# Ordering of the predicated slot picks on the Vector engine within each chunk of the edge-grouping phase

A Trainium2 kernel in raw Bass, reviewed for correctness before it was run.

## The reference

~~~python
import numpy as np
import jax
import jax.numpy as jnp
def _softmax(x, axis=-1):
    return jax.nn.softmax(x, axis=axis)
def _gelu(x):
    return jax.nn.gelu(x, approximate=True)
def _silu(x):
    return jax.nn.silu(x)
def _sigmoid(x):
    return jax.nn.sigmoid(x)
def _layernorm(x, axis=-1, eps=1e-05):
    m = jnp.mean(x, axis=axis, keepdims=True)
    v = jnp.var(x, axis=axis, keepdims=True)
    return (x - m) / jnp.sqrt(v + eps)
def _scatter_add(tgt, idx, src, axis=0):
    return tgt.at[idx].add(src)
def _segment_sum(src, seg, n):
    return jax.ops.segment_sum(src, seg, n)
kernel_name = 'mk_gnn_preln_d2_gnn_r8_896af3'
def setup_inputs(seed: int=0):
    np.random.seed(seed)
    _w = jnp.asarray
    def _rec_inputs():
        import jax
        import jax.numpy as jnp
        _gk = jax.random.key(seed)
        x = -8.776e-05 + 1 * jax.random.normal(jax.random.fold_in(_gk, 1), (1250, 512), jnp.float32)
        _s = jax.random.randint(jax.random.fold_in(_gk, 2), (20000,), 0, 1250, jnp.int32)
        _d = jax.random.randint(jax.random.fold_in(_gk, 3), (20000,), 0, 1250, jnp.int32)
        _loop = jnp.arange(1250, dtype=jnp.int32)
        src = jnp.concatenate([_s, _d, _loop])
        dst = jnp.concatenate([_d, _s, _loop])
        _o = jnp.argsort(dst, stable=True)
        src = src[_o]
        dst = dst[_o]
        edge_weight = jax.random.uniform(jax.random.fold_in(_gk, 13), (41250,), jnp.float32, 0.0, 0.999998)
        return (x, src, dst, edge_weight)
    x, src, dst, edge_weight = _rec_inputs()
    def _L0_gnn_setup():
        import jax, jax.numpy as jnp
        import numpy as np
        N_NODES = 1250
        N_EDGES = 20000
        D_FEAT = 512
        OUT_CH = 512
        key = jax.random.key(seed)
        k1, k2, k3, k4 = jax.random.split(key, 4)
        x = jax.random.normal(k1, (N_NODES, D_FEAT), dtype=jnp.float32)
        edge_index = jax.random.randint(k2, (N_EDGES, 2), 0, N_NODES, dtype=jnp.int64)
        W = jax.random.normal(k3, (OUT_CH, 2 * D_FEAT), dtype=jnp.float32) / np.sqrt(2 * D_FEAT)
        b = jax.random.normal(k4, (OUT_CH,), dtype=jnp.float32) * 0.01
        return {'x': x, 'edge_index': edge_index, 'num_local_nodes': N_NODES, 'W': W, 'b': b}
    _L0_gnn_all = _L0_gnn_setup()
    _L0_gnn_in = {k: v for k, v in _L0_gnn_all.items() if k in ('W', 'b')}
    del _L0_gnn_all
    def _L1_gnn_setup():
        import jax, jax.numpy as jnp
        import numpy as np
        N_NODES = 12500
        N_EDGES = 50000
        IN_FT = 512
        OUT_FT = 512
        key = jax.random.key(seed)
        k_feat, k_ei, k_ew, k_w, k_a = jax.random.split(key, 5)
        feat = jax.random.normal(k_feat, (N_NODES, IN_FT), dtype=jnp.float32)
        edge_index = jax.random.randint(k_ei, (2, N_EDGES), 0, N_NODES, dtype=jnp.int64)
        edge_weight = jax.random.uniform(k_ew, (N_EDGES,), dtype=jnp.float32)
        bound = float(np.sqrt(6.0 / (IN_FT + OUT_FT)))
        W = jax.random.uniform(k_w, (OUT_FT, IN_FT), dtype=jnp.float32, minval=-bound, maxval=bound)
        alpha = jnp.array(0.25, dtype=jnp.float32)
        return {'feat': feat, 'edge_index': edge_index, 'edge_weight': edge_weight, 'num_nodes': N_NODES, 'W': W, 'alpha': alpha}
    _L1_gnn_all = _L1_gnn_setup()
    _L1_gnn_in = {k: v for k, v in _L1_gnn_all.items() if k in ('W', 'alpha')}
    del _L1_gnn_all
    return {'x': x, 'src': src, 'dst': dst, 'edge_weight': edge_weight, 'L0_gnn_W': _L0_gnn_in['W'], 'L0_gnn_b': _L0_gnn_in['b'], 'L1_gnn_W': _L1_gnn_in['W'], 'L1_gnn_alpha': _L1_gnn_in['alpha']}
def reference(x, src, dst, edge_weight, L0_gnn_W, L0_gnn_b, L1_gnn_W, L1_gnn_alpha):
    import jax
    import jax.numpy as jnp
    def _L0_gnn_ref(x, edge_index, num_local_nodes, W, b):
        import jax, jax.numpy as jnp
        import numpy as np
        N_NODES = 1250
        N_EDGES = 20000
        D_FEAT = 512
        OUT_CH = 512
        src = edge_index[:, 0]
        tgt = edge_index[:, 1]
        x_i = x[src]
        x_j = x[tgt]
        x_ij = jnp.concatenate([x_i, x_j], axis=1)
        m_ij = jax.nn.relu(x_ij @ W.T + b)
        out = jax.ops.segment_sum(m_ij, src, num_segments=num_local_nodes)
        return out
    def _L1_gnn_ref(feat, edge_index, edge_weight, num_nodes, W, alpha):
        import jax, jax.numpy as jnp
        import numpy as np
        N_NODES = 12500
        N_EDGES = 50000
        IN_FT = 512
        OUT_FT = 512
        h = jnp.einsum('ni,oi->no', feat, W)
        row, col = (edge_index[0], edge_index[1])
        msgs = h[row] * edge_weight[:, None]
        out = jax.ops.segment_sum(msgs, col, num_segments=num_nodes)
        return jnp.where(out >= 0, out, alpha * out)
    edge_index = jnp.stack([src, dst])
    edge_index_t = jnp.stack([src, dst], axis=1)
    h = jnp.maximum(_layernorm(x, axis=-1), 0.0)
    x = x + _L0_gnn_ref(h, edge_index_t, 1250, L0_gnn_W, L0_gnn_b)
    h = jnp.maximum(_layernorm(x, axis=-1), 0.0)
    x = x + _L1_gnn_ref(h, edge_index, edge_weight, 1250, L1_gnn_W, L1_gnn_alpha)
    return x
_drawn_inputs = setup_inputs
def setup_inputs(seed=0):
    import zlib
    import numpy as np
    out = dict(_drawn_inputs(seed))
    spreads = {}
    factors = {'L0_gnn_b': 3.811}
    for name, (base, spread) in spreads.items():
        noise = np.random.default_rng([zlib.crc32(name.encode()), seed]).standard_normal(out[name].shape)
        drawn = base * np.exp(spread * noise) if base else spread * noise
        out[name] = jnp.asarray(drawn.astype(out[name].dtype))
    for name, factor in factors.items():
        out[name] = (out[name] * factor).astype(out[name].dtype)
    return out
~~~

## The kernel before

This version failed with a data race:

~~~text
RaceCondition: Single-core race (core 0)
WRITE(planes) without proper synchronization with prior op WRITE(planes) which is DVE instruction #65, but this WRITE is only synchronized with DVE instructions through #63.
Prior Instruction I-787 : DVE CopyPredicated wait:S[prefixed]>=1 out=[dt.float32@planes_set:[[462, 125], [1, 462]]] in=[dt.uint16@hot_set:[[6600, 125], [1, 462]], dt.float32@psum1_set+2048:[[4096, 125], [1, 462]]]  update:S[picked]++1
Current Instruction I-789 : DVE CopyPredicated wait:S[prefixed]>=2 out=[dt.float32@planes_set:[[462, 125], [1, 462]]] in=[dt.uint16@hot_set+462:[[6600, 125], [1, 462]], dt.float32@psum1_set+2560:[[4096, 125], [1, 462]]]  update:S[picked]++1
~~~

Parts that the change does not touch are left out, as marked.

~~~python
from contextlib import ExitStack
import concourse.bass as bass
from concourse import mybir
ALU = mybir.AluOpType
ACT = mybir.ActivationFunctionType
AX = mybir.AxisListType
F32 = mybir.dt.float32
F32R = mybir.dt.float32r
BF16 = mybir.dt.bfloat16
F16 = mybir.dt.float16
I32 = mybir.dt.int32
U16 = mybir.dt.uint16
P = 128
N = 1250
D = 512
E = 41250
BN = 125
NBLK = N // BN
NBKT = NBLK * NBLK
EROWS = 125
ECOLS = E // EROWS
TILE = 128
GRP = 4
PAIR = 2
MAXT = (E + (TILE - 1) * NBKT) // TILE + NBLK * (PAIR - 1)
NGRP = -(-MAXT // GRP)
NT = NGRP * GRP
TABLE_FIELDS = 2
FIELDS = 4
W_AT, CODE_AT = 0, 1
PIECES = 3
PIECE_AT = 1
RING = 4
CHUNK = 66
NCHUNK = ECOLS // CHUNK
PICK = 7
NPICK = -(-NBKT // PICK)
HCOLS = 11
KIND = "DADAV" * (CHUNK // 5) + "D" * (CHUNK % 5)
DMA_AT = [c for c in range(CHUNK) if KIND[c] == "D"]
PE_AT = [c for c in range(CHUNK) if KIND[c] != "D"]
NPE = len(PE_AT)
ACT_BEFORE = [sum(KIND[c] == "A" for c in PE_AT[:i]) for i in range(NPE + 1)]
DVE_BEFORE = [sum(KIND[c] == "V" for c in PE_AT[:i]) for i in range(NPE + 1)]
OUTSTANDING = 16
UNROLL = 4
KC = D // P
OHW = BN + 1
MAGIC = 12582912.0
EPS = 1e-5
SHIFT_S = 64
IN_RANGE = "the offsets come from counts of started blocks and buckets, 1 to 10 or 100 by construction"
assert EROWS * ECOLS == E and NCHUNK * CHUNK == ECOLS and ECOLS % HCOLS == 0 and CHUNK % 2 == 0
assert 2 * NCHUNK == NBLK and (NGRP - 4) % UNROLL == 0 and UNROLL % 2 == 0
def build(nc, x, src, dst, edge_weight, w0, b0, w1, alpha, out):
    table_dram = nc.dram_tensor("edge_table", [P * NT, TABLE_FIELDS], F32).ap()
    with ExitStack() as top:
        def sb(name, shape, dt, scope=top, side="left"):
            return scope.enter_context(nc.sbuf_tensor(name, shape, dt, side=side))
        def sem(name):
            return top.enter_context(nc.semaphore(name))
        S = sb("S", [P, NBLK, D], F32)
# ... lines 63 to 107 left out
        with ExitStack() as scope:
# ... lines 109 to 139 left out
            planes = sb1("planes", [EROWS, PICK, CHUNK], F32)
            slot = sb1("slot", [EROWS, CHUNK], F32)
            slot_tmp = sb1("slot_tmp", [EROWS, 2, CHUNK], F32)
            tile_no = sb1("tile_no", [EROWS, ECOLS], F32)
            lane = sb1("lane", [EROWS, ECOLS], F32)
            row_no = sb1("row_no", [EROWS, ECOLS], I32)
            bkt_small = sb1("bkt_small", [NBKT, 8], F32)
            w0T = [sb1(f"w0T_{part}", [P, 2 * KC, D], F32R) for part in ("hi", "lo")]
            bias_r = [sb1(f"bias_{part}", [1, D], F32R) for part in ("hi", "lo")]
            n_bkt, t1, t2, t3, src_start, col_base, dst_coef, all_one = (bkt_small[:, i:i + 1] for i in range(8))
            h1 = sb1("h1", [BN, D], F32)
            h1T = [sb1(f"h1T_{part}", [P, KC, BN + 1], F32R) for part in ("hi", "lo")]
            sums = sb1("sums", [BN, 3, NBLK], F32)
            psum = scope.enter_context(nc.psum_tensor("psum1", [P, 8, 512], F32))
            code_ps = psum[:, 0, 0:NT]
            weight_ps = psum[:, 1, 0:NT]
            hist_ps = psum[0:HCOLS * NBLK, 0, 0:HCOLS * NBLK]
            total_ps = psum[0:EROWS, 1, 0:NBKT]
            base_col_ps = psum[0:NBKT, 1, 128:129]
            HALF = CHUNK // 2
            count_ps = psum[0:NBLK, 2:4, 0:HALF * NBLK]
            turn_ps = psum[:, 6, 0:KC * BN].rearrange("p (c n) -> p c n", c=KC)
            AB_BANK = (7, 6)
            edges_in = sem("edges_in")
            weight_in = sem("weight_in")
            x_in = sem("x_in")
            w_loaded = sem("w_loaded")
            small_in = sem("small_in")
            consts = sem("consts")
            dconst = sem("dconst")
            pool_own = sem("pool_own")
            cleared = sem("cleared")
            cleared_dram = sem("cleared_dram")
            vstep = sem("vstep")
            blk_ready = sem("blk_ready")
            local_ready = sem("local_ready")
            fields_ready = sem("fields_ready")
            code_ready = sem("code_ready")
            digits_ready = sem("digits_ready")
            grouped = sem("grouped")
            hist_done = sem("hist_done")
            spread_done = sem("spread_done")
            totals = sem("totals")
            base_ready = sem("base_ready")
            base_col = sem("base_col")
            base_out = sem("base_out")
            table_coef = sem("table_coef")
            started_ready = sem("started_ready")
            tables_ps = sem("tables_ps")
            tables_out = sem("tables_out")
            counted = sem("counted")
            count_out = sem("count_out")
            scan_step = sem("scan_step")
            base_rows = sem("base_rows")
            rows_in = sem("rows_in")
            hot_made = sem("hot_made")
            prefixed = sem("prefixed")
            picked = sem("picked")
            slot_math = sem("slot_math")
            slots_ready = sem("slots_ready")
            col_hot = sem("col_hot")
            act_pieces = sem("act_pieces")
            dve_pieces = sem("dve_pieces")
            placed = sem("placed")
            scattered = sem("scattered")
            table_in = sem("table_in")
            weights_ready = sem("weights_ready")
            act_own = sem("act_own")
            std_ready = sem("std_ready")
            rstd_ready = sem("rstd_ready")
            w_ps = sem("w_ps")
            w_full = sem("w_full")
            w_hi = sem("w_hi")
            w_lo = sem("w_lo")
            h_ready = sem("h_ready")
            h_ps = sem("h_ps")
            hT_hi = sem("hT_hi")
            hT_lo = sem("hT_lo")
            ab_ps = sem("ab_ps")
            ab_hi_out = sem("ab_hi_out")
            ab_low = sem("ab_low")
            ab_out = sem("ab_out")
            with nc.Block() as block:
                @block.sync
                def _(sp):
                    sp.dma_start(src_i[:], src.rearrange("(p c) -> p c", p=EROWS)).then_inc(edges_in, 16)
                    sp.dma_start(dst_i[:], dst.rearrange("(p c) -> p c", p=EROWS)).then_inc(edges_in, 16)
                    sp.dma_start(weight[:], edge_weight.rearrange("(p c) -> p c", p=EROWS)).then_inc(weight_in, 16)
                    sp.dma_start(w_in[:], w0.rearrange("(o p) i -> p o i", p=P)).then_inc(w_loaded, 16)
                    sp.dma_start(bias_row[:], b0.rearrange("(a d) -> a d", a=1)).then_inc(small_in, 16)
                    sp.dma_start(alpha_t[:], alpha.rearrange("(a d) -> a d", a=1).to_broadcast([P, 1])).then_inc(small_in, 16)
                    sp.dma_start(S[0:BN], x.rearrange("(b p) d -> p b d", p=BN)).then_inc(x_in, 16)
                    sp.wait_ge(cleared, 1)
                    sp.dma_start(table_dram.rearrange("(p t) f -> p (t f)", p=P),
                                 zeros.rearrange("p t f -> p (t f)")).then_inc(cleared_dram, 16)
                    for k in range(NCHUNK):
                        sp.wait_ge(base_rows, 2 * k + 2)
                        for r, part in enumerate((base_hi, base_lo)):
                            sp.dma_start(hot[EROWS + r:EROWS + r + 1].rearrange("p (s d) c -> p s (d c)", s=NBLK),
                                         part.rearrange("s d c -> s (d c)")).then_inc(rows_in, 16)
                    sp.wait_ge(scattered, 16 * len(DMA_AT) * NCHUNK)
                    sp.wait_ge(slots_ready, NCHUNK)
                    sp.dma_start(raw.rearrange("p t f -> p (t f)"),
                                 table_dram.rearrange("(p t) f -> p (t f)", p=P)).then_inc(table_in, 16)
                    sp.wait_ge(table_in, 16)
                    sp.wait_ge(small_in, 32)
                @block.gpsimd
                def _(pool):
                    steps = [0]
                    def own(ins):
                        steps[0] += 1
                        ins.then_inc(pool_own, 1)
                        pool.wait_ge(pool_own, steps[0])
                    pool.iota(iota[:], [[1, NT]], base=0, channel_multiplier=0,
                              allow_small_or_imprecise_dtypes=True).then_inc(consts, 1)
                    own(pool.memset(ones[:], 1.0))
                    pool.affine_select(out=ident[:], in_=ones[:], compare_op=ALU.is_equal, fill=0.0, base=0,
                                       pattern=[[-1, P]], channel_multiplier=1).then_inc(consts, 1)
                    own(pool.affine_select(out=before[:], in_=ones[:], compare_op=ALU.is_gt, fill=0.0, base=0,
                                           pattern=[[1, P]], channel_multiplier=-1))
                    pool.affine_select(out=before[:], in_=before[:], compare_op=ALU.is_gt, fill=1.0, base=EROWS,
                                       pattern=[[0, P]], channel_multiplier=-1).then_inc(consts, 1)
                    pool.memset(zeros[:], 0.0).then_inc(cleared, 1)
                    own(pool.memset(keep[:], 1.0))
                    pool.memset(keep[:, :, 0], 0.0).then_inc(consts, 1)
                    own(pool.iota(n_bkt, [[0, 1]], base=0, channel_multiplier=1,
                                  allow_small_or_imprecise_dtypes=True))
                    pool.iota(minus_no[:], [[0, 1]], base=-1, channel_multiplier=-1,
                              allow_small_or_imprecise_dtypes=True).then_inc(consts, 1)
                    pool.wait_ge(blk_ready, 1)
                    own(pool.tensor_scalar(local[:], blk[:], -float(BN), None, ALU.mult))
                    own(pool.tensor_tensor(local[:], local[:], node_f[:], ALU.add))
                    own(pool.tensor_scalar(local[:, 0, :], local[:, 0, :], float(TILE), float(SHIFT_S * TILE + 1), ALU.mult, ALU.add))
                    pool.tensor_tensor(local[:, 0, :], local[:, 0, :], local[:, 1, :], ALU.add).then_inc(local_ready, 1)
                    pool.wait_ge(weight_in, 16)
                    own(pool.tensor_copy(fields[:, :, W_AT], weight[:]))
                    own(pool.tensor_copy(fields[:].bitcast(F32R)[:, :, CODE_AT + 1], weight[:]))
                    pool.tensor_tensor(fields[:, :, CODE_AT + 2], weight[:], fields[:, :, CODE_AT + 1],
                                       ALU.subtract).then_inc(fields_ready, 1)
                    for i in range(2 * KC):
                        pool.wait_ge(w_full, i + 1)
                        pool.tensor_tensor(w0T[1][:, i, :], w0T_full[i % 2][:], w0T[0][:, i, :].bitcast(F32),
                                           ALU.subtract).then_inc(w_lo, 1)
                    pool.wait_ge(small_in, 32)
                    own(pool.tensor_copy(bias_r[0][:], bias_row[:]))
                    own(pool.tensor_tensor(bias_r[1][:], bias_row[:], bias_r[0][:].bitcast(F32), ALU.subtract))
                    pool.tensor_copy(ones_r[:], ones[0:1, :]).then_inc(w_lo, 1)
                    own(pool.memset(all_one, 1.0))
                    own(pool.tensor_scalar(t1, n_bkt, -(NBLK - 1) / 2, 1.0 / NBLK, ALU.add, ALU.mult))
                    own(pool.tensor_scalar(t2, t1, MAGIC, None, ALU.add))
                    own(pool.tensor_scalar(t3, t2, -MAGIC, -float(NBLK), ALU.add, ALU.mult))
                    own(pool.tensor_tensor(t1, n_bkt, t3, ALU.add))
                    own(pool.tensor_scalar(t2, t1, -1.0, 1.0, ALU.mult, ALU.add))
                    own(pool.tensor_scalar(src_start, t2, 0.0, None, ALU.max))
                    pool.tensor_scalar(dst_coef, src_start, -float(NBLK), 1.0, ALU.mult, ALU.add).then_inc(table_coef, 1)
                    pool.wait_ge(cleared_dram, 16)
                    pool.wait_ge(code_ready, 1)
                    n = 0
                    for k in range(NCHUNK):
                        pool.wait_ge(slots_ready, k + 1)
                        for at in DMA_AT:
                            c = k * CHUNK + at
                            if n >= OUTSTANDING:
                                pool.wait_ge(scattered, 16 * (n - OUTSTANDING + 1))
                            pool.indirect_dma_start(
                                table_dram[:, :], bass.IndirectOffsetOnAxis(ap=row_no[:, c:c + 1], axis=0),
                                fields[:, c, 0:TABLE_FIELDS], None).then_inc(scattered, 16)
                            n += 1
                    pool.wait_ge(weights_ready, 1)
                    own(pool.tensor_copy(weight_h[:], weight_all))
                    pool.tensor_tensor(weight_l[:], weight_all, weight_h[:].bitcast(F32), ALU.subtract)
                @block.vector
                def _(dve):
                    steps = [0]
                    def own(ins):
                        steps[0] += 1
                        ins.then_inc(vstep, 1)
                        dve.wait_ge(vstep, steps[0])
                    def hot_of_block(k, s):
                        cols = slice(k * CHUNK, (k + 1) * CHUNK)
                        dve.tensor_tensor(hot[0:EROWS, s * NBLK:(s + 1) * NBLK, :], dig_d[:, :, cols],
                                          dig_s[:, s, cols].unsqueeze(1).to_broadcast([EROWS, NBLK, CHUNK]),
                                          ALU.mult).then_inc(hot_made, 1)
                    def bases(k):
                        dve.wait_ge(count_out, k + 1)
                        if k > 0:
                            own(dve.tensor_copy(counts[:, :, 0], base[:, :, CHUNK]))
                        dve.tensor_tensor_scan(base.rearrange("s d c -> s (d c)"), keep.rearrange("s d c -> s (d c)"),
                                               counts.rearrange("s d c -> s (d c)"), 0.0, ALU.mult,
                                               ALU.add).then_inc(scan_step, 1)
                        if k > 0:
                            dve.wait_ge(rows_in, 32 * k)
                        dve.wait_ge(scan_step, k + 1)
                        dve.tensor_copy(base_hi[:], base[:, :, 0:CHUNK]).then_inc(base_rows, 1)
                        dve.wait_ge(base_rows, 2 * k + 1)
                        dve.tensor_tensor(base_lo[:], base[:, :, 0:CHUNK], base_hi[:], ALU.subtract).then_inc(base_rows, 1)
                    def pick(k, g):
                        n = k * NPICK + g
                        nb = min(PICK, NBKT - g * PICK)
                        dve.wait_ge(prefixed, n + 1)
                        dve.copy_predicated(planes[:, 0:nb, :].rearrange("p b c -> p (b c)"),
                                            hot[0:EROWS, g * PICK:g * PICK + nb, :].rearrange("p b c -> p (b c)").bitcast(U16),
                                            psum[0:EROWS, 4 + n % 2, 0:nb * CHUNK]).then_inc(picked, 1)
                    def slots(k):
                        cols = slice(k * CHUNK, (k + 1) * CHUNK)
                        whole, shifted = slot_tmp[:, 0, :], slot_tmp[:, 1, :]
                        dve.wait_ge(picked, (k + 1) * NPICK)
                        dve.tensor_reduce(slot[:], planes.rearrange("p b c -> p c b"), AX.X, ALU.add).then_inc(slot_math, 1)
                        dve.wait_ge(slot_math, k * 5 + 1)
                        dve.tensor_scalar(whole, slot[:], -(TILE - 1) / 2, 1.0 / TILE, ALU.add, ALU.mult).then_inc(slot_math, 1)
                        dve.wait_ge(slot_math, k * 5 + 2)
                        dve.tensor_scalar(shifted, whole, MAGIC, None, ALU.add).then_inc(slot_math, 1)
                        dve.wait_ge(slot_math, k * 5 + 3)
                        dve.tensor_scalar(tile_no[:, cols], shifted, -MAGIC, None, ALU.add).then_inc(slot_math, 1)
                        dve.wait_ge(slot_math, k * 5 + 4)
                        dve.scalar_tensor_tensor(out=lane[:, cols], in0=tile_no[:, cols], scalar=-float(TILE), in1=slot[:],
                                                 op0=ALU.mult, op1=ALU.add).then_inc(slot_math, 1)
                        dve.wait_ge(slot_math, k * 5 + 5)
                        dve.scalar_tensor_tensor(out=row_no[:, cols], in0=lane[:, cols], scalar=float(NT),
                                                 in1=tile_no[:, cols], op0=ALU.mult, op1=ALU.add).then_inc(slots_ready, 1)
                    def column(k, i):
                        q = k * NPE + i
                        r = q % RING
                        c = k * CHUNK + PE_AT[i]
                        if q >= RING:
                            dve.wait_ge(placed, q - RING + 1)
                        dve.tensor_scalar(hot_tile[r][:], iota[0:EROWS, :], tile_no[:, c:c + 1], None, ALU.is_equal)
                        if KIND[PE_AT[i]] == "A":
                            dve.tensor_scalar(hot_lane[r][:], iota_h[:], lane[:, c:c + 1], None,
                                              ALU.is_equal).then_inc(col_hot, 1)
                        else:
                            shape = [EROWS, PIECES, TILE]
                            dve.scalar_tensor_tensor(out=lane_piece[r][:], in0=iota[0:EROWS, 0:TILE].unsqueeze(1).to_broadcast(shape),
                                                     scalar=lane[:, c:c + 1],
                                                     in1=fields[:, c, PIECE_AT:PIECE_AT + PIECES].unsqueeze(2).to_broadcast(shape),
                                                     op0=ALU.is_equal, op1=ALU.mult).then_inc(dve_pieces, 1)
                    def low_of_h(b):
                        dve.wait_ge(hT_hi, b + 1)
                        dve.tensor_tensor(h1T[1][:, :, 0:BN], turn_ps, h1T[0][:, :, 0:BN].bitcast(F32),
                                          ALU.subtract).then_inc(hT_lo, 1)
                    dve.memset(eps_t[:], EPS).then_inc(dconst, 1)
                    own(dve.memset(ones_row[:], 1.0))
                    dve.wait_ge(edges_in, 32)
                    own(dve.tensor_copy(node_f[:, 0, :], src_i[:]))
                    own(dve.tensor_copy(node_f[:, 1, :], dst_i[:]))
                    own(dve.tensor_scalar(blk_a[:], node_f[:], -(BN - 1) / 2, 1.0 / BN, ALU.add, ALU.mult))
                    own(dve.tensor_scalar(blk_a[:], blk_a[:], MAGIC, None, ALU.add))
                    dve.tensor_scalar(blk[:], blk_a[:], -MAGIC, None, ALU.add).then_inc(blk_ready, 1)
                    dve.wait_ge(blk_ready, 1)
                    for f, digit in enumerate((dig_s, dig_d)):
                        for v in range(NBLK):
                            dve.tensor_scalar(digit[:, v, :], blk[:, f, :], float(v), None, ALU.is_equal).then_inc(digits_ready, 1)
                    dve.wait_ge(consts, 2)
                    by = ident[0:HCOLS * NBLK, 0:HCOLS * NBLK].rearrange("p (s c) -> p s c", s=NBLK)
                    dve.tensor_reduce(same_col[:], by.rearrange("p s c -> p c s"), AX.X, ALU.add).then_inc(dconst, 1)
                    dve.tensor_reduce(same_blk[:], by, AX.X, ALU.add).then_inc(dconst, 1)
                    dve.wait_ge(digits_ready, 2 * NBLK)
                    for s in range(5):
                        hot_of_block(0, s)
                    dve.wait_ge(dconst, 3)
                    dve.wait_ge(hist_done, 1)
                    shape = [HCOLS * NBLK, NBLK, HCOLS]
                    own(dve.tensor_tensor(masked[:], hist_ps.rearrange("p (d c) -> p d c", d=NBLK),
                                          same_col[:].unsqueeze(1).to_broadcast(shape), ALU.mult))
                    own(dve.tensor_reduce(by_col[:], masked[:], AX.X, ALU.add))
                    shape = [HCOLS * NBLK, NBLK, NBLK]
                    dve.tensor_tensor(spread_sum[:], same_blk[:].unsqueeze(2).to_broadcast(shape),
                                      by_col[:].unsqueeze(1).to_broadcast(shape), ALU.mult).then_inc(spread_done, 1)
                    for s in range(5, NBLK):
                        hot_of_block(0, s)
                    dve.tensor_copy(iota_h[:], iota[0:EROWS, 0:P])
                    dve.memset(planes[:], 0.0)
                    dve.wait_ge(totals, 1)
                    own(dve.tensor_scalar(zt[:], total_ps, (TILE - 1) / 2, 1.0 / TILE, ALU.add, ALU.mult))
                    own(dve.tensor_scalar(tiles_to[:], zt[:], MAGIC, None, ALU.add))
                    own(dve.tensor_scalar(tiles_of[:], tiles_to[:], -MAGIC, None, ALU.add))
                    in_blk, pair_a, pair_b, pair_to, start = (blk_small[:, k, :] for k in range(5))
                    own(dve.tensor_reduce(in_blk, tiles_of.rearrange("p (s d) -> p s d", s=NBLK), AX.X, ALU.add))
                    own(dve.tensor_scalar(pair_a, in_blk, (PAIR - 1) / 2, 1.0 / PAIR, ALU.add, ALU.mult))
                    own(dve.tensor_scalar(pair_b, pair_a, MAGIC, None, ALU.add))
                    own(dve.tensor_scalar(pair_a, pair_b, -MAGIC, None, ALU.add))
                    own(dve.tensor_tensor_scan(pair_to, ones_row[:, 0:NBLK], pair_a, 0.0, ALU.mult, ALU.add))
                    own(dve.tensor_tensor(pair_b, pair_to, pair_a, ALU.subtract))
                    own(dve.tensor_tensor_scan(tiles_to[:], ones_row[:], tiles_of[:], 0.0, ALU.mult, ALU.add))
                    own(dve.tensor_tensor(zt[:], tiles_to[:], tiles_of[:], ALU.subtract))
                    first_of_blk = zt.rearrange("p (s d) -> p s d", s=NBLK)[:, :, 0]
                    own(dve.scalar_tensor_tensor(out=start, in0=pair_b, scalar=float(PAIR), in1=first_of_blk,
                                                 op0=ALU.mult, op1=ALU.subtract))
                    by_blk = tile_base.rearrange("p (s d) -> p s d", s=NBLK)
                    dve.tensor_tensor(by_blk, zt.rearrange("p (s d) -> p s d", s=NBLK),
                                      start.unsqueeze(2).to_broadcast([EROWS, NBLK, NBLK]), ALU.add).then_inc(base_ready, 1)
                    dve.wait_ge(base_ready, 1)
                    own(dve.tensor_tensor(own_base[:], by_blk[0:NBLK],
                                          ident[0:NBLK, 0:NBLK].unsqueeze(2).to_broadcast([NBLK, NBLK, NBLK]), ALU.mult))
                    own(dve.tensor_reduce(blk_small[0:NBLK, 5, :], own_base.rearrange("p s d -> p d s"), AX.X, ALU.add))
                    own(dve.tensor_scalar(counts[:, :, 0], blk_small[0:NBLK, 5, :], float(TILE), None, ALU.mult))
                    dve.wait_ge(consts, 5)
                    bases(0)
                    dve.wait_ge(local_ready, 1)
                    dve.tensor_scalar(fields[:].bitcast(I32)[:, :, CODE_AT], local[:, 0, :], 65536.0, None,
                                      ALU.mult).then_inc(code_ready, 1)
                    for g in range(NPICK):
                        pick(0, g)
                    slots(0)
                    dve.wait_ge(base_col, 1)
                    dve.tensor_copy(col_base, base_col_ps).then_inc(base_out, 1)
                    dve.wait_ge(code_ready, 1)
                    dve.wait_ge(fields_ready, 1)
                    dve.wait_ge(slots_ready, 1)
                    for k in range(NCHUNK):
                        for i in range(NPE):
                            column(k, i)
                            if k == 0 and i == 1:
                                dve.wait_ge(std_ready, 1)
                                dve.reciprocal(rstd[0:BN, :], sums[:, 2, :]).then_inc(rstd_ready, 1)
                                dve.wait_ge(rstd_ready, 1)
                                dve.tensor_tensor(shift[0:BN, :], neg_mean[0:BN, :], rstd[0:BN, :], ALU.mult).then_inc(rstd_ready, 1)
                            if i == 10:
                                low_of_h(2 * k)
                            if i == 29:
                                low_of_h(2 * k + 1)
                            if k + 1 < NCHUNK:
                                if i < NBLK:
                                    hot_of_block(k + 1, i)
                                if i == NBLK:
                                    dve.memset(planes[:], 0.0)
                                if i == NBLK + 1:
                                    bases(k + 1)
                                if 16 <= i < 16 + NPICK:
                                    pick(k + 1, i - 16)
                                if i == 32:
                                    slots(k + 1)
                                    dve.wait_ge(slots_ready, k + 2)
                            elif i == 0:
                                dve.wait_ge(base_out, 1)
                                dve.tensor_scalar(started[:], iota[0:NBKT, :], col_base, None, ALU.is_ge).then_inc(started_ready, 1)
                    dve.wait_ge(placed, NCHUNK * NPE)
                    dve.wait_ge(table_in, 16)
                    dve.tensor_tensor(weight_all, weight_all, weight_ps, ALU.add).then_inc(weights_ready, 1)
                    own(dve.tensor_tensor(code[:], raw[:, :, CODE_AT], code_ps, ALU.add))
                    own(dve.tensor_scalar(local_d[:], code[:].bitcast(I32), 1.0 / 65536.0, None, ALU.mult))
                    own(dve.tensor_scalar(local_s[:], local_d[:], -(TILE - 1) / 2, 1.0 / TILE, ALU.add, ALU.mult))
                    own(dve.tensor_scalar(local_s[:], local_s[:], MAGIC, None, ALU.add))
                    own(dve.tensor_scalar(local_s[:], local_s[:], -MAGIC, None, ALU.add))
                    own(dve.scalar_tensor_tensor(out=local_d[:], in0=local_s[:], scalar=-float(TILE), in1=local_d[:],
                                                 op0=ALU.mult, op1=ALU.add))
                    own(dve.tensor_scalar(local_s[:], local_s[:], -float(SHIFT_S - 1), 0.0, ALU.add, ALU.max))
                @block.tensor
                def _(pe):
                    def count(k, cols):
                        for c in cols:
                            if c == 0 and k > 0:
                                pe.wait_ge(count_out, k)
                            at = k * CHUNK + c
                            mm = pe.matmul(count_ps[:, c // HALF, (c % HALF) * NBLK:(c % HALF + 1) * NBLK],
                                           dig_s[:, :, at], dig_d[:, :, at], start=True, stop=True)
                        if CHUNK - 1 in cols:
                            mm.then_inc(counted, 1)
                    def prefix(k, g):
                        n = k * NPICK + g
                        nb = min(PICK, NBKT - g * PICK)
                        if g == 0:
                            pe.wait_ge(hot_made, (k + 1) * NBLK)
                            pe.wait_ge(rows_in, 32 * (k + 1))
                        if n >= 2:
                            pe.wait_ge(picked, n - 1)
                        pe.matmul(psum[0:EROWS, 4 + n % 2, 0:nb * CHUNK], before_b[0:EROWS + 2, 0:EROWS],
                                  hot[:, g * PICK:g * PICK + nb, :].rearrange("p b c -> p (b c)"),
                                  start=True, stop=True).then_inc(prefixed, 1)
                    def place(k, i):
                        q = k * NPE + i
                        r = q % RING
                        if KIND[PE_AT[i]] == "A":
                            pe.wait_ge(act_pieces, k * ACT_BEFORE[NPE] + ACT_BEFORE[i] + 1)
                        else:
                            pe.wait_ge(dve_pieces, k * DVE_BEFORE[NPE] + DVE_BEFORE[i] + 1)
                        for f in range(PIECES):
                            mm = pe.matmul(code_ps if f == 0 else weight_ps, lane_piece[r][:, f, :], hot_tile[r][:],
                                           start=(q == 0 and f < 2), stop=True, skip_group_check=True)
                        mm.then_inc(placed, 1)
                    def turn_w(i):
                        if i >= 2:
                            pe.wait_ge(w_full, i - 1)
                        for o in range(KC):
                            mm = pe.transpose(psum[:, 6 + i % 2, o * P:(o + 1) * P], w_in[:, o, i * P:(i + 1) * P], ident[:])
                        mm.then_inc(w_ps, 1)
                    def turn_h(b):
                        pe.wait_ge(h_ready, b + 1)
                        if b >= 1:
                            pe.wait_ge(ab_out, 2 * b)
                        for c in range(KC):
                            mm = pe.transpose(psum[:, 6, c * BN:(c + 1) * BN], h1[:, c * P:(c + 1) * P], ident[0:BN, 0:BN])
                        mm.then_inc(h_ps, 1)
                    def product(b, m):
                        pe.wait_ge(hT_lo, b + 1)
                        if b >= 1 and m == 0:
                            pe.wait_ge(ab_out, 2 * b - 1)
                        ps = psum[0:BN, AB_BANK[m], :]
                        if m == 0:
                            pe.matmul(ps, ones_r[:, 0:BN], bias_r[0][:], start=True, stop=False)
                            pe.matmul(ps, ones_r[:, 0:BN], bias_r[1][:], start=False, stop=False)
# ... lines 541 to 687 left out
        M = sb("M", [BN, NBKT, BN], F32, scope_m)
# ... lines 689 to 700 left out
        edge_ps = [psum_scope.enter_context(nc.psum_tensor(f"edge_ps{k}", [P, D], F32)) for k in range(GRP)]
        spread_ps = psum_scope.enter_context(nc.psum_tensor("spread_ps", [BN, GRP * P], F32))
        node_ps = [psum_scope.enter_context(nc.psum_tensor(f"node_ps{k}", [BN, D], F32)) for k in range(2)]
        m_ps = psum_scope.enter_context(nc.psum_tensor("m_ps", [BN, PAIR, 2, OHW], F32))
# ... lines 705 to 956 left out
        with ExitStack() as tail:
            def sb3(name, shape, dt):
                return sb(name, shape, dt, tail, "right")
            G = [sb3(f"G_{part}", [BN, NBLK, D], F32R) for part in ("hi", "lo")]
# ... lines 961 to 970 left out
            psum = tail.enter_context(nc.psum_tensor("psum3", [P, 8, 512], F32))
# ... lines 972 to 992 left out
            BATCHES = ((0, 2), (2, NBLK))
# ... lines 994 to 1153 left out
_INS = ['x', 'src', 'dst', 'edge_weight', 'L0_gnn_W', 'L0_gnn_b', 'L1_gnn_W', 'L1_gnn_alpha']
def kernel(**inputs):
# ... lines 1156 to 1161 left out
    for name in _INS:
        a = _np.ascontiguousarray(inputs[name])
        arrays[f"in_{name}_dram"] = a
        args.append(nc.dram_tensor(f"in_{name}_dram", a.shape, _mybir.dt.from_np(a.dtype), kind="ExternalInput").ap())
    out = nc.dram_tensor("out_dram", (N, D), F32, kind="ExternalOutput").ap()
# ... lines 1167 to 1170 left out
~~~

## The change

Each chunk of 66 edge columns gets its table slots from 15 prefix matmuls, each covering up to seven of the 100 buckets. The Vector engine copies every edge's own prefix value out of PSUM, under the one-hot mask, into the seven shared `planes`, and one reduction then yields the slot number. The change makes every pick after the first of a chunk wait until the preceding pick has completed. This orders the successive writes to `planes`, while two PSUM banks still let the tensor engine run ahead.

~~~diff
--- before.py
+++ after.py
@@ -336,8 +336,10 @@
                     def pick(k, g):
                         n = k * NPICK + g
                         nb = min(PICK, NBKT - g * PICK)
                         dve.wait_ge(prefixed, n + 1)
+                        if g > 0:
+                            dve.wait_ge(picked, n)
                         dve.copy_predicated(planes[:, 0:nb, :].rearrange("p b c -> p (b c)"),
                                             hot[0:EROWS, g * PICK:g * PICK + nb, :].rearrange("p b c -> p (b c)").bitcast(U16),
                                             psum[0:EROWS, 4 + n % 2, 0:nb * CHUNK]).then_inc(picked, 1)
                     def slots(k):
~~~

## The check

The check is the build for the chip, then a run in the instruction-level simulator with its race detector on. The run must end, and the outputs must be finite and agree with the reference within bounds. The ways it can end:

A. it passes
B. a data race: two accesses to the same memory (SBUF, PSUM or DRAM) that nothing orders, a PSUM bank conflict among them
C. a semaphore race: a wait that different increments can meet, or an increment or clear that is not ordered with a wait and can change what the wait sees
D. deadlock or hang: instructions wait on each other for ever, whether the build finds the cycle, the simulator stops, or the run times out
E. NaN or inf turns up in an output or on the way
F. wrong values: finite, but they differ from the reference by more than the check allows
G. a read of memory that was never written or still holds another tile's data, or an access out of bounds
H. the build refuses the kernel: no space, an operand or instruction that the hardware rules do not allow, or a check of the builder such as low-precision accumulation
I. the chip stops the program with an error

## The review, before the run

**The reported hazard.** All picks of a chunk write `planes[:, 0:nb, :]` from the same start, and program order on the Vector engine did not count as ordering. With n = k*15 + g, picks 0 to n-1 raise `picked` to exactly n. `dve.wait_ge(picked, n)` therefore means that pick n-1 has completed. Only the Vector engine increments `picked`, once per pick, 75 in all over five chunks. The awaited increment comes from an earlier instruction in the same queue, so this wait cannot form a cycle.

**The pick left without the new wait, g = 0.** It must follow the memset of `planes`.
- In chunk 0 the memset comes before a long run of `own(...)` waits on later instructions, which cover it. The old version already passed pick 0 and tripped on pick 1.
- In later chunks the memset is at `i == NBLK` and `bases(k + 1)` at `i == NBLK + 1`. Inside `bases`, `own(dve.tensor_copy(counts...))` and `dve.wait_ge(scan_step, k + 1)` wait on instructions behind the memset.
- The memset against the earlier reduction is safe. `slots` waits on `slot_math` after `tensor_reduce`, and a `slots_ready` wait follows before the next chunk's columns.

**Reduction.** `dve.wait_ge(picked, (k + 1) * NPICK)` covers all 15 picks. The last pick has nb = 2. Each edge has one hot bucket, so one plane per column holds its value and the rest stay zero; the sum is exact.

**PSUM banks 4 and 5.** Prefix n reuses the bank of pick n-2, and `pe.wait_ge(picked, n - 1)` covers that pick. Width is 7*66 = 462, inside a 512-column bank. The pick reads its bank after `prefixed >= n + 1`.

**`hot`.** `hot_of_block(k + 1, i)` overwrites it only after `slots(k)` has seen every pick, and each pick has seen its matmul. The base rows arrive on partitions 125 and 126, apart from the mask. Their DMA follows `base_rows`, and the matmul waits for the full 32 per chunk on `rows_in`.

**Slot arithmetic.** There are five `slot_math` increments per chunk, matched by waits k*5+1 to k*5+5. `row_no` signals `slots_ready`. Base values reach at most about 55,000, so the bf16 high part leaves a remainder of at most 128, which bf16 holds exactly.

**Columns.** KIND gives 27 DMA columns and 39 placed ones per chunk. Ring reuse waits `placed >= q - 3`. That carries back through `act_pieces` or `dve_pieces` to the earlier writes of `hot_tile`, `hot_lane` and `lane_piece`. The picks run at i = 16 to 30 and `slots` at 32, within 39.

**Banks 0, 1, 6 and 7.** NT is 432, so `weight_ps` overlaps `base_col_ps`. The Vector copy out of the latter precedes the first `col_hot` in its queue, and the first placement depends on that. `turn_ps` shares bank 6 with one product, ordered by `hT_lo` and `ab_out`.

**Numerics.** The bf16 mask viewed as U16 is nonzero exactly where the bucket matches. The largest code, 24189 shifted by 16, is a finite float and fits int32. Empty slots decode to 0.

**Least trusted.** The old run stopped at the second pick, so everything from chunk 0's remaining picks onward is untested in this state. The ACT program and the tail of the PE order are not visible. An interleaving that places `prefix(k + 1, g)` behind a `place` of a much later column would deadlock. The scatter throttle, `pool.wait_ge(scattered, 16 * (n - OUTSTANDING + 1))`, counts up to 16 in-flight DMAs on one semaphore. It only limits depth, and the final reader waits for the whole 2160. The visible waits form a consistent schedule, and the edit adds no cross-engine dependency.

Chances: A 71%, B 11%, C 3%, D 5%, E 1%, F 5%, G 2%, H 1%, I 1%.
Forecast: A.

## The result

The version failed with a semaphore race.

~~~text
SemaphoreRace: Pool (I-203) waits for semaphore $141 scattered >= 16, which can be met by Pool (I-155) (incremented it to 16) and also by Pool (I-200) (incremented it to 256): on hardware the wait may pass after either.
~~~

## The repair

A later version passed the same check. Against the failing version:

~~~diff
--- before.py
+++ after.py
@@ -36,28 +36,29 @@
 PICK = 7
 NPICK = -(-NBKT // PICK)
 HCOLS = 11
 KIND = "DADAV" * (CHUNK // 5) + "D" * (CHUNK % 5)
 DMA_AT = [c for c in range(CHUNK) if KIND[c] == "D"]
 PE_AT = [c for c in range(CHUNK) if KIND[c] != "D"]
 NPE = len(PE_AT)
 ACT_BEFORE = [sum(KIND[c] == "A" for c in PE_AT[:i]) for i in range(NPE + 1)]
 DVE_BEFORE = [sum(KIND[c] == "V" for c in PE_AT[:i]) for i in range(NPE + 1)]
-OUTSTANDING = 16
+BATCH = 9
+NBATCH = len(DMA_AT) * NCHUNK // BATCH
 UNROLL = 4
 KC = D // P
 OHW = BN + 1
 MAGIC = 12582912.0
 EPS = 1e-5
 SHIFT_S = 64
 IN_RANGE = "the offsets come from counts of started blocks and buckets, 1 to 10 or 100 by construction"
 assert EROWS * ECOLS == E and NCHUNK * CHUNK == ECOLS and ECOLS % HCOLS == 0 and CHUNK % 2 == 0
-assert 2 * NCHUNK == NBLK and (NGRP - 4) % UNROLL == 0 and UNROLL % 2 == 0
+assert 2 * NCHUNK == NBLK and len(DMA_AT) % BATCH == 0 and (NGRP - 4) % UNROLL == 0 and UNROLL % 2 == 0
 def build(nc, x, src, dst, edge_weight, w0, b0, w1, alpha, out):
     table_dram = nc.dram_tensor("edge_table", [P * NT, TABLE_FIELDS], F32).ap()
     with ExitStack() as top:
         def sb(name, shape, dt, scope=top, side="left"):
             return scope.enter_context(nc.sbuf_tensor(name, shape, dt, side=side))
         def sem(name):
             return top.enter_context(nc.semaphore(name))
         S = sb("S", [P, NBLK, D], F32)
         ident = sb("ident", [P, P], F32)
@@ -195,19 +196,19 @@
             hot_made = sem("hot_made")
             prefixed = sem("prefixed")
             picked = sem("picked")
             slot_math = sem("slot_math")
             slots_ready = sem("slots_ready")
             col_hot = sem("col_hot")
             act_pieces = sem("act_pieces")
             dve_pieces = sem("dve_pieces")
             placed = sem("placed")
-            scattered = sem("scattered")
+            scattered = [sem("scattered0"), sem("scattered1")]
             table_in = sem("table_in")
             weights_ready = sem("weights_ready")
             act_own = sem("act_own")
             std_ready = sem("std_ready")
             rstd_ready = sem("rstd_ready")
             w_ps = sem("w_ps")
             w_full = sem("w_full")
             w_hi = sem("w_hi")
             w_lo = sem("w_lo")
@@ -231,19 +232,20 @@
                     sp.dma_start(S[0:BN], x.rearrange("(b p) d -> p b d", p=BN)).then_inc(x_in, 16)
                     sp.wait_ge(cleared, 1)
                     sp.dma_start(table_dram.rearrange("(p t) f -> p (t f)", p=P),
                                  zeros.rearrange("p t f -> p (t f)")).then_inc(cleared_dram, 16)
                     for k in range(NCHUNK):
                         sp.wait_ge(base_rows, 2 * k + 2)
                         for r, part in enumerate((base_hi, base_lo)):
                             sp.dma_start(hot[EROWS + r:EROWS + r + 1].rearrange("p (s d) c -> p s (d c)", s=NBLK),
                                          part.rearrange("s d c -> s (d c)")).then_inc(rows_in, 16)
-                    sp.wait_ge(scattered, 16 * len(DMA_AT) * NCHUNK)
+                    for k in range(2):
+                        sp.wait_ge(scattered[k], 16 * BATCH * ((NBATCH + 1 - k) // 2))
                     sp.wait_ge(slots_ready, NCHUNK)
                     sp.dma_start(raw.rearrange("p t f -> p (t f)"),
                                  table_dram.rearrange("(p t) f -> p (t f)", p=P)).then_inc(table_in, 16)
                     sp.wait_ge(table_in, 16)
                     sp.wait_ge(small_in, 32)
                 @block.gpsimd
                 def _(pool):
                     steps = [0]
                     def own(ins):
@@ -288,29 +290,28 @@
                     own(pool.tensor_scalar(t1, n_bkt, -(NBLK - 1) / 2, 1.0 / NBLK, ALU.add, ALU.mult))
                     own(pool.tensor_scalar(t2, t1, MAGIC, None, ALU.add))
                     own(pool.tensor_scalar(t3, t2, -MAGIC, -float(NBLK), ALU.add, ALU.mult))
                     own(pool.tensor_tensor(t1, n_bkt, t3, ALU.add))
                     own(pool.tensor_scalar(t2, t1, -1.0, 1.0, ALU.mult, ALU.add))
                     own(pool.tensor_scalar(src_start, t2, 0.0, None, ALU.max))
                     pool.tensor_scalar(dst_coef, src_start, -float(NBLK), 1.0, ALU.mult, ALU.add).then_inc(table_coef, 1)
                     pool.wait_ge(cleared_dram, 16)
                     pool.wait_ge(code_ready, 1)
-                    n = 0
                     for k in range(NCHUNK):
                         pool.wait_ge(slots_ready, k + 1)
-                        for at in DMA_AT:
+                        for n, at in enumerate(DMA_AT):
                             c = k * CHUNK + at
-                            if n >= OUTSTANDING:
-                                pool.wait_ge(scattered, 16 * (n - OUTSTANDING + 1))
+                            batch = (k * len(DMA_AT) + n) // BATCH
+                            if n % BATCH == 0 and batch >= 2:
+                                pool.wait_ge(scattered[batch % 2], 16 * BATCH * (batch // 2))
                             pool.indirect_dma_start(
                                 table_dram[:, :], bass.IndirectOffsetOnAxis(ap=row_no[:, c:c + 1], axis=0),
-                                fields[:, c, 0:TABLE_FIELDS], None).then_inc(scattered, 16)
-                            n += 1
+                                fields[:, c, 0:TABLE_FIELDS], None).then_inc(scattered[batch % 2], 16)
                     pool.wait_ge(weights_ready, 1)
                     own(pool.tensor_copy(weight_h[:], weight_all))
                     pool.tensor_tensor(weight_l[:], weight_all, weight_h[:].bitcast(F32), ALU.subtract)
                 @block.vector
                 def _(dve):
                     steps = [0]
                     def own(ins):
                         steps[0] += 1
                         ins.then_inc(vstep, 1)
~~~

## Which parts matter

Each of these was run through the same check:

- the repair without its part at lines 54 to 54 (from `assert 2 * NCHUNK == NBLK and (NGRP - 4) % UNROLL == 0 and UNROLL % 2 `) of the failing version: passed the check

## Why

**The fault.** It lies in the Pool engine's scatter loop, which the change did not touch:

`if n >= OUTSTANDING:`
`pool.wait_ge(scattered, 16 * (n - OUTSTANDING + 1))`

Every scatter ends in `.then_inc(scattered, 16)` on the same semaphore, and `OUTSTANDING` is 16. The first throttle wait comes at n = 16, still inside chunk 0, since `DMA_AT` has 27 entries. By then the scatters n = 0 to 15 have been issued, and together they can raise `scattered` to 16 * 16 = 256. The wait asks for 16 * (16 - 16 + 1) = 16.

No wait stands between those sixteen scatters, so nothing orders their completions. The count can reach 16 through any one of them. The tool's two numbers are these extremes: one Pool instruction took the count to 16, another to 256, and the wait for 16 "can be met by" both. The line was meant to say that the oldest scatter has finished, but the count does not identify which one has. Each later trip has the same form.

**Why it appeared now.** The first scatter waits for `slots_ready`, which `slots(0)` raises only after all 15 picks of chunk 0. The earlier version was stopped at its second pick, before any scatter. The added `dve.wait_ge(picked, n)` removed that stop, and this older fault became the first one. The added wait stays unchanged in the version that passed.

**The repair.** The scatters are grouped in batches of nine, and batches alternate between `scattered[0]` and `scattered[1]`. There are 135 scatters and so 15 batches. Batch b, from 2 on, first waits for `16 * BATCH * (batch // 2)` on its own semaphore.
- At batch 2 that is 144 on `scattered[0]`.
- Only batch 0 has used that semaphore, and 9 * 16 = 144 is everything it can give.
- Batch 2 adds nothing until the wait has passed.

Each wait therefore asks for the whole amount issued so far on its semaphore. It is met only when all of those scatters have completed, whatever their order. This cures the ambiguity and does not merely hide it. The depth limit becomes at most 18 scatters.

The waits in the sync program follow from the split: 8 batches give 1152 and 7 give 1008, together the former 2160. The former wait for 2160 was itself unambiguous, since it was the full total.

**What has no part in it.** The repair without the assertion on `len(DMA_AT) % BATCH == 0` passed the check. It guards the alignment of batches with chunks, which 27 / 9 = 3 already satisfies. The other lines of the repair were not run separately.

**Not settled.** No run shows whether another batch size, one semaphore drained completely between batches, or no throttle at all would pass (not run). Nothing shown says how deep the Pool queue may safely become.

## On a chip

The wait can pass early on a chip too: the Trainium skill's page "DMA: Bandwidth & Descriptors" reports that with two DMAs in flight on one semaphore, the later one's engine completions can fill the count before the earlier one has landed. In the code shown no buffer is reused on the strength of this wait, and the final read waits for all 2160, so wrong data is not to be expected. What is lost is the assurance that the oldest scatter is done. The Trainium skill's page "Debugging Trainium Hangs" names too many descriptors on the Pool queue as a cause of hangs; whether this backlog could grow that far is not shown.

## The review in hindsight

The review found the place, listed it among its least trusted points, and discounted it: the throttle "counts up to 16 in-flight DMAs on one semaphore. It only limits depth, and the final reader waits for the whole 2160." It weighed whether data could be damaged, and gave a wait that protects no data little chance of failing. The class C it had been given is about the wait itself, whether different increments can meet it, and needs no data hazard.

Putting in n = 16 would have shown it. The wait asks for 16, sixteen unordered scatters can supply 256, and any one of them suffices. The comparison was close at hand. The review noted that the matmul waits for "the full 32 per chunk on `rows_in`", a wait for everything issued, while the throttle waits for a small part. C received 3%.

Two judgements held. The `picked` wait was analysed correctly, since it stands in the version that passed. The remark that "everything from chunk 0's remaining picks onward is untested in this state" was also right. It should have lowered the 71% given to A, because the scatter loop belongs to that untested part.

## What to carry to other kernels

For every wait on a semaphore that DMAs raise, compare the awaited value with the total that all DMAs which may be issued on it before the wait passes can add. If the total is larger and nothing orders the completions of those DMAs, the wait can be met by different DMAs and does not say which one finished, even when it serves only as a throttle. Make such waits ask for the full amount issued, for example with batches that alternate between two semaphores. After a repair that lets a run go further, check the code beyond the old stopping point as new code.
